# A change to a kernel

A Trainium2 kernel in raw Bass. Each change is traced through the code before it is run; then its result is given, and at the end why.

## The inputs

From the reference program:

~~~python
kernel_name = 'mk_gps_d2_gnn_r32_ce4fe8'
~~~

The reference program's inputs, by name, type and shape:

~~~text
x: float32 [3125, 256]
src: int32 [53125]
dst: int32 [53125]
L0_gnn_weight: float32 [256, 256]
L0_gnn_bias: float32 [256]
L0_mix_Wqkv: float32 [768, 256]
L0_mix_bqkv: float32 [768]
L0_mix_Wproj: float32 [256, 256]
L0_mix_bproj: float32 [256]
L0_mix_temperature: float32 [1, 8, 1, 1]
L0_ffn_attention_mask: float32 [8, 1, 1, 128]
L0_ffn_wr: float32 [256, 1]
L0_ffn_br: float32 [1]
L0_ffn_w1: float32 [256, 1024]
L0_ffn_b1: float32 [1024]
L0_ffn_w2: float32 [1024, 256]
L0_ffn_b2: float32 [256]
L1_gnn_Wq: float32 [256, 256]
L1_gnn_Wk: float32 [256, 256]
L1_gnn_Wv: float32 [256, 256]
L1_gnn_Wo_w: float32 [256, 256]
L1_gnn_Wo_b: float32 [256]
L1_gnn_ln1_g: float32 [256]
L1_gnn_ln1_b: float32 [256]
L1_gnn_ln2_g: float32 [256]
L1_gnn_ln2_b: float32 [256]
L1_gnn_ffn_w1: float32 [256, 512]
L1_gnn_ffn_b1: float32 [512]
L1_gnn_ffn_w2: float32 [512, 256]
L1_gnn_ffn_b2: float32 [256]
L1_mix_Wq: float32 [256, 8, 256]
L1_mix_bq: float32 [8, 256]
L1_mix_Wk: float32 [256, 8, 256]
L1_mix_bk: float32 [8, 256]
L1_mix_Wv: float32 [256, 8, 256]
L1_mix_bv: float32 [8, 256]
L1_mix_Wo: float32 [8, 256, 256]
L1_mix_bo: float32 [256]
L1_mix_proj: float32 [256, 256]
L1_mix_W1: float32 [256, 256]
L1_mix_bias1: float32 [256]
L1_mix_W2: float32 [256, 256]
L1_mix_bias2: float32 [256]
L1_mix_g1: float32 [256]
L1_mix_beta1: float32 [256]
L1_mix_g2: float32 [256]
L1_mix_beta2: float32 [256]
L1_ffn_W1: float32 [256, 1024]
L1_ffn_b1: float32 [1024]
L1_ffn_Wg: float32 [1024, 8]
L1_ffn_bg: float32 [8]
L1_ffn_Wd: float32 [8, 1024, 256]
L1_ffn_bd: float32 [8, 256]
~~~

## The kernel

This version passes the check below. Parts that the changes do not touch are left out, as marked.

~~~python
from contextlib import ExitStack
import numpy as np
import concourse.bass as bass
from concourse import mybir
F32 = mybir.dt.float32
I32 = mybir.dt.int32
ALU = mybir.AluOpType
ACT = mybir.ActivationFunctionType
AX = mybir.AxisListType
P = 125
T = 25
N = P * T
# ... lines 13 to 15 left out
D = 256
# ... lines 17 to 72 left out
    def sb(self, name, shape, dt=F32):
        self.core.count += 1
        return self.stack.enter_context(self.nc.sbuf_tensor(f"{name}_{self.core.count}", shape, dt))
# ... lines 76 to 81 left out
    def sem(self, name):
        self.core.count += 1
        self.sems.append(self.stack.enter_context(self.nc.semaphore(f"{name}_{self.core.count}")))
        return self.sems[-1]
def node_rows(table):
    return table.rearrange("(p j) d -> p j d", p=P)
def row(vector, n):
    return vector.rearrange("(a d) -> a d", a=1).broadcast_to([n, vector.shape[0]])
# ... lines 90 to 94 left out
def node_stats(k, s, eps, var_ready, sd_ready):
# ... lines 96 to 105 left out
    v.tensor_scalar(k.RSTD[:], k.MV[:, :, 1], eps, None, ALU.add).then_inc(var_ready, 1)
    v.wait_ge(sd_ready, 1)
# ... lines 108 to 164 left out
def stage_edges(k, firstrow):
    nc, a = k.nc, k.a
    with k.scope() as s:
# ... lines 168 to 175 left out
        before = s.sb("before", [EP, EP])
# ... lines 177 to 179 left out
        x_loaded = s.sem("x_loaded")
        loaded, none, wide_ready, rows_ready = s.sem("loaded"), s.sem("none"), s.sem("wide_ready"), s.sem("rows_ready")
        with nc.Block() as block:
            @block.sync
            def _(sp):
# ... lines 185 to 193 left out
                sp.dma_start(k.X, node_rows(a["x"])).then_inc(x_loaded, 16)
                sp.wait_ge(loaded, 112)
                sp.wait_ge(x_loaded, 16)
# ... lines 197 to 203 left out
            def _(v):
# ... lines 205 to 210 left out
                v.tensor_copy(wide[:, 1, :], dstf[:, TE - 1:TE].to_broadcast([EP, EP])).then_inc(wide_ready, 1)
# ... lines 212 to 234 left out
def stage_weights0(k, s0, W):
    nc, a = k.nc, k.a
    with k.scope() as s:
# ... lines 238 to 240 left out
        loaded, turned, taken = s.sem("loaded"), s.sem("turned"), s.sem("taken")
        with nc.Block() as block:
            @block.sync
            def _(sp):
# ... lines 245 to 247 left out
                sp.dma_start(s0.bias[:], row(a["L0_mix_bqkv"], P)).then_inc(loaded, 16)
                sp.dma_start(s0.second[:], a["c_second"]).then_inc(loaded, 16)
                sp.dma_start(s0.fac[:], row(a["L0_mix_temperature"], P)).then_inc(loaded, 16)
                sp.dma_start(s0.bsum[:, 0, :], row(a["L0_gnn_bias"], P)).then_inc(loaded, 16)
                sp.dma_start(s0.bsum[:, 1, :], row(a["L0_mix_bproj"], P)).then_inc(loaded, 16)
# ... lines 253 to 275 left out
CW = 16
STEPS = TE // CW
SUBS = ((0, 4), (4, 8), (8, 12), (12, 16))
class EdgeSums:
    def __init__(self, k, s, table, run, G):
        self.k, self.nc, self.table, self.G = k, k.nc, table, G
# ... lines 282 to 296 left out
    def sync(self, sp):
        with sp.Fori(0, STEPS) as n:
            for s, (lo, hi) in enumerate(SUBS):
                sp.wait_ge(self.summed, 4 * n + s + 5)
                sp.dma_start(self.run[:, bass.ds(n * CW + lo, hi - lo), :], self.G[:, lo:hi, :]).then_inc(self.out[s], 16)
# ... lines 302 to 306 left out
    def sub(self, v, n, s):
        lo, hi = SUBS[s]
        G, k = self.G, self.k
# ... lines 310 to 317 left out
def stage_layer0_mix(k, s0):
# ... lines 319 to 322 left out
    with k.scope() as s:
# ... lines 324 to 337 left out
        G = s.sb("G", [EP, CW, D])
        KVP = s.ps("KVP", [128, HH + 1, 512])
        PT = s.ps("PT", [128, 2, 512])
        PS, PY, PYT, PO = KVP[0:V1, 0:2, 0:4 * P], KVP[0:P, 2, :], KVP[:, 3, :], KVP[0:P, 4, :]
        sem = s.sem
# ... lines 343 to 350 left out
        with nc.Block() as block:
# ... lines 352 to 358 left out
            def _(v):
# ... lines 360 to 365 left out
                def scaled(part, i, h0, nh, item, at=0):
# ... lines 367 to 373 left out
                    v.tensor_reduce(nr, sq, AX.X, ALU.add).then_inc(norm_ready, 1)
# ... lines 375 to 401 left out
                for half in range(2):
                    constant_features(KEYS[2])
                    for i in range(ITERS):
                        j = half * ITERS + i
                        for b in range(B):
# ... lines 407 to 410 left out
                            if b == 0:
                                v.wait_ge(v_free, j + 1)
                                v.tensor_tensor(VV[:, :, 1:V1].rearrange("p (b h) d -> p b h d", b=B),
                                                five(2, i, half * HH, HH).rearrange("p b (h d) -> p b h d", h=HH),
                                                bias(2, half * HH, HH).rearrange("p (h d) -> p h d", h=HH).unsqueeze(1)
                                                .to_broadcast([P, B, HH, DH]), ALU.add).then_inc(v_ready, 1)
# ... lines 417 to 443 left out
                def add(i, b):
                    n = i * B + b
                    v.wait_ge(out_ready, n + 1)
                    v.tensor_tensor(k.X[:, n, :], PO[:, 0:D], k.X[:, n, :], ALU.add).then_inc(out_free, 1)
# ... lines 448 to 601 left out
def stage_layer0_nodes(k, s0):
    nc, a = k.nc, k.a
    with k.scope() as s:
        base = s.sb("base", [EP, P])
        G = k.QKV[:, :, 0:D]
        GM = s.sb("GM", [EP, B, P])
        bias = s.sb("bias", [P, D])
        PS = s.ps("PS", [P, 8, 512])
        sem = s.sem
        loaded, open_ready, sums_ready, sums_used = (sem(x) for x in ("loaded", "open_ready", "sums_ready", "sums_used"))
# ... lines 612 to 650 left out
def stage_normalise(k, eps, XNT=None, ranked=None, XN=None, tables=None, W=None, KEPT=None, beside=None):
    nc, a = k.nc, k.a
    with k.scope() as s:
        s.stat = s.sb("stat", [P, B, 6])
        s.mv = s.sb("mv", [P, B, 2])
# ... lines 656 to 674 left out
        sem = s.sem
        loaded, var_ready, sd_ready = sem("loaded"), sem("var_ready"), sem("sd_ready")
# ... lines 677 to 683 left out
        with nc.Block() as block:
            @block.sync
            def _(sp):
                for m, (w, _) in enumerate(tables if tables and load_w else ()):
                    sp.dma_start(W[:, :, m * D:(m + 1) * D], chunks(w)).then_inc(loaded, 16)
                if ranked:
                    sp.dma_start(wr[:], row(a["L0_ffn_wr"].rearrange("d o -> (d o)"), P)).then_inc(loaded, 16)
                    sp.dma_start(br[:], row(a["L0_ffn_br"], P)).then_inc(loaded, 16)
# ... lines 692 to 707 left out
            def _(v):
# ... lines 709 to 713 left out
                with v.Fori(0, ITERS) as i:
                    for b in range(B):
# ... lines 716 to 718 left out
                        v.tensor_scalar(XS[:, b, :], k.X[:, n, :], k.MV[:, n, 0:1], k.RSTD[:, bass.ds(n, 1)],
                                        ALU.subtract, ALU.mult).then_inc(rows_ready, 1)
# ... lines 721 to 760 left out
            def _(act):
# ... lines 762 to 765 left out
                act.wait_ge(var_ready, 1)
                nc.scalar.activation(k.SD[:], k.RSTD[:], ACT.Sqrt).then_inc(sd_ready, 1)
# ... lines 768 to 793 left out
            def _(pool):
# ... lines 795 to 797 left out
                if XN is not None or ranked:
                    with pool.Fori(0, ITERS) as i:
                        for b in range(B):
                            n = i * B + b
                            pool.wait_ge(rows_ready, n + 1)
                            if ranked:
                                nc.gpsimd.tensor_tensor(k.X[:, n, :], k.X[:, n, :], XS[:, b, :], ALU.add).then_inc(rows_kept, 1)
                            else:
                                nc.gpsimd.tensor_copy(XN[:, n, 0:D], XS[:, b, :]).then_inc(rows_kept, 1)
# ... lines 807 to 811 left out
class Selection:
# ... lines 813 to 817 left out
        self.after = s.sb("after", [P, P])
        self.loaded, self.ties_ready, self.before_ready = s.sem("ranks_loaded"), s.sem("ties_ready"), s.sem("before_ready")
    def sync(self, sp):
        sp.dma_start(self.wrow[:], row(self.k.weights.rearrange("n d -> (n d)"), P)).then_inc(self.loaded, 16)
# ... lines 822 to 853 left out
def stage_layer0_ffn(k, f, XNT):
    nc, a = k.nc, k.a
    with k.scope() as s:
# ... lines 857 to 864 left out
        PS = s.ps("PS", [P, 512])
        selection = Selection(k, f, s, PS)
        sem = s.sem
        loaded, h_ready, h_free, ht_ready, ht_free, y_ready, y_free, y_kept, go, y_biased = (sem(x) for x in (
            "loaded", "h_ready", "h_free", "ht_ready", "ht_free", "y_ready", "y_free", "y_kept", "go", "y_biased"))
        with nc.Block() as block:
            @block.sync
            def _(sp):
# ... lines 873 to 876 left out
                sp.dma_start(b2[:], row(a["L0_ffn_b2"], P)).then_inc(loaded, 16)
# ... lines 878 to 920 left out
            def _(pool):
                pool.wait_ge(loaded, 64)
                with pool.Fori(0, ITERS) as i:
# ... lines 924 to 926 left out
                    nc.gpsimd.tensor_tensor(rows, rows, b2[:].unsqueeze(1).to_broadcast([P, B, D]), ALU.add).then_inc(y_biased, 1)
# ... lines 928 to 940 left out
def stage_gate(k, r, XNT, XN):
    nc, a = k.nc, k.a
    with k.scope() as s:
# ... lines 944 to 948 left out
        after = s.sb("after", [P, P])
# ... lines 950 to 968 left out
        PS = s.ps("PS", [128, 512])
        sem = s.sem
# ... lines 971 to 975 left out
        NL = 16 * 7
        with nc.Block() as block:
            @block.sync
            def _(sp):
# ... lines 980 to 982 left out
                sp.dma_start(bg[:], row(a["L1_ffn_bg"], P)).then_inc(loaded, 16)
# ... lines 984 to 990 left out
                sp.wait_ge(loaded, NL)
                sp.wait_ge(cleared, 16 * (SLOTS // SG))
            @block.gpsimd
            def _(pool):
# ... lines 995 to 997 left out
                for n in range(T):
                    nc.gpsimd.indirect_dma_start(out=k.by_expert, out_offset=bass.IndirectOffsetOnAxis(ap=r.pos[:, n:n + 1], axis=0),
                                                 in_=XN[:, n, 0:D], in_offset=None).then_inc(scattered, 16)
# ... lines 1001 to 1034 left out
            def _(act):
                act.sem_inc(h_free, 4)
                act.sem_inc(ht_free, 4)
                act.wait_ge(loaded, NL)
# ... lines 1039 to 1053 left out
            def _(v):
                v.memset(zeros[:], 0.0).then_inc(zeroed, 1)
                v.memset(ones[:], 1.0)
                v.wait_ge(loaded, NL)
# ... lines 1058 to 1066 left out
                v.tensor_tensor(lg[:], lg[:], bcast(one[:], NE), ALU.subtract).then_inc(shifted, 1)
# ... lines 1068 to 1084 left out
                v.tensor_reduce(cnt[:], key[:].rearrange("p t e -> p e t"), AX.X, ALU.add).then_inc(counted, 1)
# ... lines 1086 to 1137 left out
        sem = s.sem
# ... lines 1139 to 1251 left out
def stage_combine(k, r, out):
    nc = k.nc
    with k.scope() as s:
# ... lines 1255 to 1257 left out
        with nc.Block() as block:
# ... lines 1259 to 1273 left out
            def _(sp):
                for g in range(ITERS):
                    sp.wait_ge(x_ready, g + 1)
                    sp.dma_start(node_rows(out)[:, g * B:(g + 1) * B, :], k.X[:, g * B:(g + 1) * B, :]).then_inc(stored, 16)
# ... lines 1278 to 1291 left out
def stage_layer1_rows(k, XN, XNT):
    nc, a = k.nc, k.a
    with k.scope() as s:
        s.stat = s.sb("stat", [P, B, 6])
        s.mv = s.sb("mv", [P, B, 2])
# ... lines 1297 to 1305 left out
        sem = s.sem
        loaded, var_ready, sd_ready, w_ready, kept = (sem(x) for x in ("loaded", "var_ready", "sd_ready", "w_ready", "kept"))
# ... lines 1308 to 1311 left out
        with nc.Block() as block:
            @block.sync
            def _(sp):
                for m, w in enumerate((a["L1_gnn_Wq"], a["L1_gnn_Wk"], a["L1_gnn_Wv"])):
                    sp.dma_start(W[:, :, m * D:(m + 1) * D], chunks(w)).then_inc(loaded, 16)
                    sp.dma_start(WL[:, m * D:(m + 1) * D], row(w[UNIT:D, :].rearrange("o d -> (o d)"), 128)).then_inc(loaded, 16)
                sp.dma_start(node_rows(k.xkept), k.X).then_inc(kept, 16)
# ... lines 1319 to 1330 left out
            def _(v):
# ... lines 1332 to 1341 left out
                with v.Fori(0, ITERS) as i:
                    for b in range(B):
# ... lines 1344 to 1346 left out
                        v.tensor_scalar(XS[:, b, 0:UNIT], k.X[:, n, 0:UNIT], k.MV[:, n, 0:1], k.RSTD[:, bass.ds(n, 1)],
                                        ALU.subtract, ALU.mult).then_inc(rows_ready, 1)
# ... lines 1349 to 1373 left out
            def _(act):
# ... lines 1375 to 1377 left out
                act.wait_ge(var_ready, 1)
                nc.scalar.activation(k.SD[:], k.RSTD[:], ACT.Sqrt).then_inc(sd_ready, 1)
# ... lines 1380 to 1399 left out
            def _(pool):
                pool.sem_inc(rows_kept, B)
                with pool.Fori(0, ITERS) as i:
                    for b in range(B):
                        n = i * B + b
                        pool.wait_ge(rows_ready, n + 1)
                        nc.gpsimd.tensor_copy(XN[:, n, :], XS[:, b, :]).then_inc(rows_kept, 1)
def piece_at(slot):
    return max(0, min(STEPS1 * PIECES1, (slot - 8) * 4 // 5))
class Edges1:
    def __init__(self, k, s):
# ... lines 1411 to 1415 left out
        self.S = s.sb("scores", [EP, H, S1])
# ... lines 1417 to 1419 left out
        self.M = s.sb("maxima", [EP, H, S1])
# ... lines 1421 to 1423 left out
        self.ends = s.sb("ends", [EP, H, EP])
# ... lines 1425 to 1458 left out
    def begin(self, v):
        v.memset(self.MK[:], 0.0)
        v.memset(self.M[:], 0.0)
# ... lines 1462 to 1467 left out
    def piece(self, v, e):
# ... lines 1469 to 1475 left out
        if part == 1:
            v.tensor_reduce(self.S[:, :, 1:S1].rearrange("p h t -> p t h"), Q.rearrange("p t (h d) -> p t h d", h=H),
                            AX.X, ALU.add).then_inc(self.q_used, 1)
            v.tensor_scalar(self.S[:, :, 0], self.M[:, :, S1 - 1], self.same(n), None, ALU.mult)
            v.tensor_copy(self.MK[:, 0:H * S1].rearrange("p (h t) -> p h t", t=S1)[:, :, 1:S1],
                          self.same(n, 0, CW1).unsqueeze(1).to_broadcast([EP, H, CW1]))
            v.drain()
        if part == 2:
            scores = self.S[:].rearrange("p h t -> p (h t)")
# ... lines 1485 to 1487 left out
            v.tensor_tensor(self.M[:].rearrange("p h t -> p (h t)"), self.F[:], self.R[:], ALU.max)
            v.drain()
            v.tensor_tensor(self.S[:], self.S[:], self.M[:], ALU.subtract).then_inc(self.less, 1)
            v.tensor_copy(KV[:, :, D - H:D], self.M[:, :, 1:S1].rearrange("p h t -> p t h"))
        if part == 3:
# ... lines 1493 to 1495 left out
            v.tensor_tensor(r, r, self.E[:, :, 1:S1].rearrange("p h t -> p t h").unsqueeze(3).to_broadcast([EP, CW1, H, V1]),
# ... lines 1497 to 1513 left out
    def exps(self, act, n):
        act.wait_ge(self.less, n + 1)
        self.nc.scalar.activation(self.E[:], self.S[:], ACT.Exp, scale=SCALE1).then_inc(self.weighed, 1)
    def tails(self, v, PS):
        k = self.k
        last = self.rows_of(STEPS1 - 1)[:, CW1 - 1, :].rearrange("p (h e) -> p h e", e=V1)
        tail = self.M[:, :, S1 - 1]
        v.tensor_tensor(self.ends[:], k.IDENT[:].unsqueeze(1).to_broadcast([EP, H, EP]), bcast(tail, EP), ALU.mult
                        ).then_inc(self.ends_ready, 1)
        v.wait_ge(self.ends_spread, 1)
        for q in range(2):
            v.tensor_tensor(self.masked[:, 4 * q:4 * q + 4, :], PS[:, q, :].rearrange("p (h n) -> p h n", h=4),
                            k.GROUP[:].unsqueeze(1).to_broadcast([EP, 4, EP]), ALU.mult)
        v.drain()
        v.tensor_reduce(self.GMX[:], self.masked[:], AX.X, ALU.max)
        v.drain()
        v.tensor_tensor(self.TE_[:], tail, self.GMX[:], ALU.subtract).then_inc(self.tail_less, 1)
# ... lines 1531 to 1534 left out
    def tails_spread(self, pe, PS):
        pe.wait_ge(self.ends_ready, 1)
        for q in range(2):
            ins = self.nc.tensor.matmul(PS[:, q, :], self.ones[:], self.ends[:, 4 * q:4 * q + 4, :], start=True, stop=True)
# ... lines 1539 to 1542 left out
def stage_layer1_mix(k, XN, XNT):
    nc, a = k.nc, k.a
    with k.scope() as s:
# ... lines 1546 to 1552 left out
        M = [s.sb(f"M{j}", [128, KC, 512]) for j in range(3)]
# ... lines 1554 to 1556 left out
        PHI = [s.sb(f"PHI{b}", [P, KD]) for b in range(4)]
        PQT = [s.sb(f"PQT{b}", [128, 2, P]) for b in range(4)]
        squares = s.sb("squares", [P, KD])
        sq = s.sb("sq", [P, 4])
# ... lines 1561 to 1566 stand in the diff
        TP = s.ps("TP", [128, 2, 512])
        sem = s.sem
        fixed, begun, proj_turned, proj_ready = (sem(x) for x in ("fixed", "begun", "proj_turned", "proj_ready"))
        raw_loaded = {m: sem("loaded_" + m) for m in "qkvo"}
# ... lines 1571 to 1574 left out
        pqt_ready, o_ready, up_free = sem("pqt_ready"), sem("o_ready"), sem("up_free")
# ... lines 1576 to 1587 left out
        with nc.Block() as block:
            @block.sync
            def _(sp):
                def load(m, h):
# ... lines 1592 to 1594 left out
                        sp.wait_ge(w_turned, preps(m, h - 1))
                    if m == "o":
                        sp.dma_start(RAW[m][:], a["L1_mix_Wo"].rearrange("h (c p) n -> h p c n", p=128)[h]).then_inc(raw_loaded[m], 16)
                    else:
# ... lines 1599 to 1604 stand in the diff
                        sp.dma_start(bias[:, m, :, c], x.rearrange("h (c p) -> c p h", p=128)[c],
                                     allow_slow_non_contiguous=True).then_inc(fixed, 16)
                for m in "qvo":
                    load(m, 0)
                load("k", 1)
                loads = 1
                for n in range(STEPS1):
                    edges.keep(sp, n)
                    if loads < H and piece_at(HEAD * (loads - 1) + T + 5) < (n + 1) * PIECES1:
                        for m in "qvo":
                            load(m, loads)
                        if loads + 1 < H:
                            load("k", loads + 1)
                        loads += 1
# ... lines 1619 to 1623 left out
            def _(pe):
# ... lines 1625 to 1631 left out
                def prep_products(m, h, j):
# ... lines 1633 to 1635 left out
                    for c in range(KC):
                        for kc in range(KC):
                            nc.tensor.matmul(UP[:, 0, c * KD:c * KD + KD], WT[:, kc, c * 128:c * 128 + 128], PJ[:, kc, :],
                                             start=(kc == 0), stop=(kc == KC - 1))
                    for c in range(KC):
                        for kc in range(KC):
                            ins = nc.tensor.transpose(UP[:, 1, c * KD + kc * 128:c * KD + kc * 128 + 128],
                                                      WT[:, kc, c * 128:c * 128 + 128], k.IDENT[:])
                    ins.then_inc(prod_ready, 1)
                def values_out(h):
# ... lines 1646 to 1648 left out
                    for c in range(KC):
                        for kc in range(KC):
                            ins = nc.tensor.matmul(UP[:, 0, c * D:c * D + D], WT[:, kc, c * 128:c * 128 + 128], RAW["o"][:, kc, :],
                                                   start=(kc == 0), stop=(kc == KC - 1))
                    ins.then_inc(prod_ready, 1)
                def kernels(g):
# ... lines 1655 to 1659 left out
                    for c in range(KC):
                        ins = nc.tensor.matmul(ZU[0:P, g % 3, :], XNT[:, c, n * P:n * P + P], M[g // T % 3][:, c, :],
                                               start=(c == 0), stop=(c == KC - 1))
                    ins.then_inc(zu_ready, 1)
                def key_sums(g):
# ... lines 1665 to 1668 left out
                    for c in range(KC):
                        ins = nc.tensor.matmul(AP[:, c, :], XN[:, n, c * 128:c * 128 + 128], PHI[g % 4][:],
# ... lines 1671 to 1680 left out
                def keys_out(h):
                    pe.wait_ge(at_ready, h + 1)
                    pe.wait_ge(vo_ready, h + 1)
                    for r in range(2):
                        for c in range(KC):
                            ins = nc.tensor.matmul(UP[:, r, 0:D + 1], AT[:, c, r * 128:r * 128 + 128], WVO[:, c, :],
                                                   start=(c == 0), stop=(c == KC - 1))
                    ins.then_inc(ko_ready, 1)
                def outputs(q):
                    if q % T == 0:
                        pe.wait_ge(ko_kept, q // T + 1)
                    pe.wait_ge(pqt_ready, q + 1)
                    if q >= 2:
                        pe.wait_ge(up_free, q - 1)
                    for r in range(2):
# ... lines 1696 to 1702 stand in the diff
                                                  PR[:, r, kc * 128:kc * 128 + 128], k.IDENT[:])
                ins.then_inc(proj_turned, 1)
                prep_turn("k", 0)
                pe.wait_ge(proj_ready, 1)
                prep_products("k", 0, 0)
                for g in range(TILES + OUT):
# ... lines 1709 to 1717 left out
                    if g < TILES:
# ... lines 1719 to 1722 left out
                        if i == Q_PROD:
                            if h:
                                pe.wait_ge(up_free, h * T)
# ... lines 1726 to 1738 left out
            def _(act):
                def keep_products(m, h, j):
                    act.wait_ge(prod_ready, preps(m, h))
                    nc.scalar.activation(M[j % 3][:, :, KD:512], UP[:, 0, :].rearrange("p (c m) -> p c m", c=KC), ACT.Copy)
                    nc.scalar.activation(M[j % 3][:, :, 0:KD], UP[:, 1, :].rearrange("p (c m) -> p c m", c=KC), ACT.Copy
                                         ).then_inc(m_ready, 1)
                def keep_values(h):
                    act.wait_ge(prod_ready, preps("v", h))
                    nc.scalar.activation(WVO[:, :, 0:D], UP[:, 0, :].rearrange("p (c d) -> p c d", c=KC), ACT.Copy
# ... lines 1748 to 1759 left out
                def keep_turned(g, q):
                    act.wait_ge(phi_used, g + 1)
                    if q >= 4:
                        act.wait_ge(o_ready, q - 3)
# ... lines 1764 to 1770 left out
                def keep_keys(h):
                    act.wait_ge(ko_ready, h + 1)
                    nc.scalar.activation(KO[:], UP[:, :, 0:D + 1], ACT.Copy).then_inc(ko_kept, 1)
# ... lines 1774 to 1798 left out
            def _(v):
                def turned_weights(m, h):
# ... lines 1801 to 1807 left out
                    v.tensor_tensor(WT[:], w, bcast(last_row[:], D), ALU.subtract)
# ... lines 1809 to 1811 left out
                def add(q):
                    h, n = q // T, q % T
                    z = rz[:, q % 2:q % 2 + 1]
                    v.wait_ge(o_ready, q + 1)
# ... lines 1816 to 1822 stand in the diff
                v.memset(AP[:], 0.0)
                v.memset(epsb[:], EPS_ATT)
                v.memset(WVO[:, :, D], 0.0)
                v.drain().then_inc(a_zeroed, 1)
                v.tensor_copy(WVO[:, KC - 1, D:D + 1], k.IDENT[:, 127:128])
                v.tensor_reduce(epsum[:], XNT[:], AX.X, ALU.add)
                v.drain()
                v.tensor_scalar(epsum[:], epsum[:], EPS_ATT, None, ALU.mult)
                edges.begin(v)
# ... lines 1832 to 1838 stand in the diff
                    if query(g - ADD) is not None:
                        add(query(g - ADD))
                    if g < TILES:
                        if i == Q_TURN + 1:
# ... lines 1843 to 1856 left out
class Path:
    def __init__(self, k, s, name, nh, func, turned, hidden, result, w1, bias1, w2, bias2, g1, be1, g2):
# ... lines 1859 to 1861 left out
        sb, sem = (lambda x, *r: s.sb(name + x, *r)), (lambda x: s.sem(name + x))
# ... lines 1863 to 1866 left out
        self.bcol = sb("bcol", [128, KC])
        self.vec = sb("vec", [P, 4, D])
        self.S = sb("S", [P, RING, D])
        self.NH = sb("NH", [P, RING, D])
# ... lines 1871 to 1877 stand in the diff
        (self.bias_ready, self.w_ready, self.s_ready, self.n_ready, self.turned, self.rt_ready, self.h_ready, self.ht_ready,
         self.o_ready, self.o_free, self.res_ready, self.n2_ready, self.added) = (sem(x) for x in (
             "bias_ready", "w_ready", "s_ready", "n_ready", "turned", "rt_ready", "h_ready", "ht_ready", "o_ready", "o_free",
             "res_ready", "n2_ready", "added"))
        self.loads = 9
    def sync(self, sp, loaded):
        small = dict(allow_slow_non_contiguous=True)
        sp.dma_start(self.W1[:], chunks(self.w1)).then_inc(loaded, 16)
        sp.dma_start(self.b1[:], self.bias1.rearrange("(c p) -> p c", p=128), **small).then_inc(loaded, 16)
        sp.dma_start(self.gcol[:], self.g1.rearrange("(c p) -> p c", p=128), **small).then_inc(loaded, 16)
        sp.dma_start(self.bcol[:], self.be1.rearrange("(c p) -> p c", p=128), **small).then_inc(loaded, 16)
        for m, x in enumerate((self.g1, self.be1, self.g2, self.bias2)):
            sp.dma_start(self.vec[:, m, :], row(x, P)).then_inc(loaded, 16)
# ... lines 1891 to 1903 left out
    def statistics(self, v, src, mv, which):
        v.bn_stats(self.stat[:, which, :], src)
        v.drain()
        v.bn_aggr(mv, self.stat[:, which, :])
    def first_norm(self, v, t, mv, rstd):
        NH = self.NH[:, t % RING, :]
        if t >= RING:
            v.wait_ge(self.turned, t - RING + 1)
            v.wait_ge(self.res_ready, t - RING + 1)
        v.tensor_scalar(NH, self.S[:, t % RING, :], mv[:, 0:1], rstd, ALU.subtract, ALU.mult).then_inc(self.n_ready, 1)
    def second_sum(self, v, t, mv):
        v.wait_ge(self.o_ready, t + 1)
        v.wait_ge(self.res_ready, t + 1)
        v.tensor_tensor(self.S2[:], self.OP, self.RES[:, t % RING, :], ALU.add).then_inc(self.o_free, 1)
        v.drain()
        self.statistics(v, self.S2[:], mv, 1)
# ... lines 1920 to 1926 stand in the diff
        if t >= RING:
            pool.wait_ge(self.o_free, t - RING + 1)
        self.nc.gpsimd.tensor_tensor(RES, self.NH[:, t % RING, :], self.vec[:, 0, :], ALU.mult)
        pool.drain()
# ... lines 1931 to 1940 stand in the diff
            ins = self.nc.tensor.transpose(self.TR[:, c * P:c * P + P], self.NH[:, t % RING, c * 128:c * 128 + 128],
                                           self.k.IDENT[0:P, 0:P])
        ins.then_inc(self.turned, 1)
# ... lines 1944 to 1954 left out
    def result(self, pe, t):
        pe.wait_ge(self.ht_ready, t + 1)
        if t:
            pe.wait_ge(self.o_free, t)
        for c in range(self.nh):
            ins = self.nc.tensor.matmul(self.OP, self.HT[:, t % 2, c, :], self.W2[:, c, :], start=(c == 0), stop=(c == self.nh - 1))
        ins.then_inc(self.o_ready, 1)
# ... lines 1962 to 1967 left out
    def activate(self, act, t):
        act.wait_ge(self.h_ready, t + 1)
        if t >= 2:
            act.wait_ge(self.o_ready, t - 1)
# ... lines 1972 to 1974 left out
RING = 3
LATE = 8
def stage_posts(k, XN):
    nc, a = k.nc, k.a
    with k.scope() as s:
        PS = s.ps("PS", [128, 8, 512])
        TS, WB, TM = PS[0:P, 0, 0:D], PS[0:P, 1, 0:D], PS[:, 2, 0:KC * P]
        M = Path(k, s, "M_", 2, ACT.Relu, TM, PS[:, 3, :], PS[0:P, 4, 0:D], a["L1_mix_W1"], a["L1_mix_bias1"],
                 a["L1_mix_W2"], a["L1_mix_bias2"], a["L1_mix_g1"], a["L1_mix_beta1"], a["L1_mix_g2"])
        G = Path(k, s, "G_", 4, ACT.Gelu, PS[:, 5, 0:KC * P], PS[:, 6, :], PS[0:P, 7, 0:D], a["L1_gnn_ffn_w1"],
# ... lines 1985 to 1989 left out
        GM = s.sb("GM", [EP, T, P])
        A = s.sb("A", [P, T, RW])
        MX = s.sb("MX", [P, T, H])
# ... lines 1993 to 2017 stand in the diff
        with nc.Block() as block:
# ... lines 2019 to 2029 stand in the diff
                sp.wait_ge(x_loaded, 16)
            @block.gpsimd
            def _(pool):
                def gather(n):
                    nc.gpsimd.indirect_dma_start(out=A[:, n, :], out_offset=None, in_=k.run,
                                                 in_offset=bass.IndirectOffsetOnAxis(ap=k.LAST[:, n:n + 1], axis=0)
                                                 ).then_inc(rows, 16)
                def mixed_rows(t):
# ... lines 2038 to 2050 stand in the diff
                pool.wait_ge(loaded, NL)
                mixed_rows(0)
                mixed_rows(1)
                pool.wait_ge(folded, 1)
                for slot in range(SLOTS1):
                    g = slot - LATE
                    for n in range(3 + 4 * slot, min(T, 7 + 4 * slot)):
                        gather(n)
                    if tile(slot + 2):
# ... lines 2060 to 2076 stand in the diff
                def tail_rows(n):
                    if n:
                        pe.wait_ge(ts_free, n)
                    nc.tensor.matmul(TS, GM[:, n, :], k.RLAST[:, 0:D], start=True, stop=True).then_inc(ts_ready, 1)
                def turn_messages(n):
                    pe.wait_ge(msg_ready, n + 1)
                    for c in range(KC):
                        ins = nc.tensor.transpose(TM[:, c * P:c * P + P], MSG[:, n % 2, c * 128:c * 128 + 128], k.IDENT[0:P, 0:P])
                    ins.then_inc(msg_turned, 1)
                def messages_out(n):
                    pe.wait_ge(mt_ready, n + 1)
                    if n:
                        pe.wait_ge(first_ready, n)
                    for c in range(KC):
                        ins = nc.tensor.matmul(WB, MT[:, n % 2, c, :], WO[:, c, :], start=(c == 0), stop=(c == KC - 1))
                    ins.then_inc(wo_ready, 1)
                pe.wait_ge(loaded, NL)
                M.fold_tensor(pe)
                G.fold_tensor(pe)
                for slot in range(SLOTS1):
                    g = slot - LATE
# ... lines 2098 to 2102 left out
                    if tile(slot - 2):
                        M.result(pe, slot - 2)
                    if tile(g - 2):
                        messages_out(g - 2)
                    if tile(g - 5):
                        G.result(pe, g - 5)
                    if tile(slot):
                        if g >= 2:
                            pe.wait_ge(mt_ready, g - 1)
                        if slot:
                            pe.wait_ge(M.rt_ready, slot)
                        M.turn(pe, slot)
# ... lines 2115 to 2118 left out
                    if tile(g - 4):
                        G.hidden(pe, g - 4)
                    if tile(slot - 1):
                        M.hidden(pe, slot - 1)
                    if tile(g - 3):
                        if g > 3:
                            pe.wait_ge(G.rt_ready, g - 3)
                        G.turn(pe, g - 3)
                    if tile(g - 1):
                        pe.wait_ge(M.rt_ready, min(slot + 1, T))
                        if g > 1:
                            pe.wait_ge(mt_ready, g - 1)
                        turn_messages(g - 1)
            @block.scalar
            def _(act):
                def keep_messages(n):
                    act.wait_ge(msg_turned, n + 1)
                    if n >= 2:
                        act.wait_ge(wo_ready, n - 1)
                    nc.scalar.activation(MT[:, n % 2], TM.rearrange("p (c n) -> p c n", c=KC), ACT.Copy).then_inc(mt_ready, 1)
                for slot in range(-1, SLOTS1):
                    g = slot - LATE
                    if tile(slot):
                        M.keep_turned(act, slot)
                    if tile(g - 4):
                        G.activate(act, g - 4)
                    if tile(slot - 1):
                        M.activate(act, slot - 1)
                    if tile(g - 3):
                        G.keep_turned(act, g - 3)
                    if tile(g - 1):
                        keep_messages(g - 1)
                    if slot == LATE - 1:
                        act.wait_ge(less_ready, 1)
                        nc.scalar.activation(EE[:], EE[:], ACT.Exp, scale=SCALE1).then_inc(exp_ready, 1)
                    act.wait_ge(var_ready, slot + 2)
                    nc.scalar.activation(sd[:], var[:], ACT.Sqrt).then_inc(sd_ready, 1)
            @block.vector
            def _(v):
                def message_shares():
# ... lines 2159 to 2163 left out
                    v.tensor_tensor(EE[:, 0], here, MX[:], ALU.subtract)
                    v.tensor_tensor(EE[:, 1], tail, MX[:], ALU.subtract)
# ... lines 2166 to 2176 left out
                    v.tensor_tensor(DN[:, 0], DN[:, 0], k.HAS[:].unsqueeze(2).to_broadcast([P, T, H]), ALU.mult)
# ... lines 2178 to 2181 left out
                def messages(n):
                    own = A[:, n, H:RW].rearrange("p (h e) -> p h e", e=V1)[:, :, 1:V1]
                    v.wait_ge(ts_ready, n + 1)
                    v.tensor_tensor(TB[:].rearrange("p (h d) -> p h d", h=H), TS.rearrange("p (h d) -> p h d", h=H),
                                    bcast(EE[:, 1, n, :], DH), ALU.mult).then_inc(ts_free, 1)
                    v.tensor_tensor(TA[:].rearrange("p (h d) -> p h d", h=H), own, bcast(EE[:, 0, n, :], DH), ALU.mult)
                    if n >= 2:
                        v.wait_ge(msg_turned, n - 1)
                    v.drain()
# ... lines 2191 to 2205 stand in the diff
                v.tensor_tensor(ends[:, 0, :], ends[:, 0, :], ends[:, 1, :], ALU.add)
                v.drain().then_inc(folded, 1)
                M.fold_vector(v)
                v.memset(MV[:], 1.0)
# ... lines 2210 to 2212 left out
                for slot in range(-1, SLOTS1):
                    g = slot - LATE
                    v.drain()
                    if tile(slot - 2):
                        M.second_sum(v, slot - 2, MV[:, 1, :])
                    if tile(g - 2):
                        graph_first(g - 2)
                    if tile(g - 5):
                        G.second_sum(v, g - 5, MV[:, 3, :])
                    if tile(slot + 1):
                        mixed_first(slot + 1)
                    if slot == LATE - 1:
                        message_shares()
                    v.drain()
                    v.tensor_tensor(var[:], MV[:, :, 1], eps[:], ALU.add).then_inc(var_ready, 1)
                    if slot == -1:
                        G.fold_vector(v)
                    if slot == 0:
                        for n in range(T):
# ... lines 2232 to 2237 stand in the diff
                    if tile(slot - 2):
                        M.second_norm(v, slot - 2, MV[:, 1, :], var[:, 1:2])
                    if tile(g - 2):
                        G.first_norm(v, g - 2, MV[:, 2, :], var[:, 2:3])
                    if tile(g - 5):
                        G.second_norm(v, g - 5, MV[:, 3, :], var[:, 3:4])
                    if tile(slot + 1):
                        M.first_norm(v, slot + 1, MV[:, 0, :], var[:, 0:1])
def layer1_mix(k):
    with k.scope() as f:
        k.ACC = f.sb("ACC", [P, T, D])
        XN = f.sb("XN", [P, T, D])
        k.XL = f.sb("XL", [P, T])
        with k.scope() as g:
            XNT = g.sb("XNT", [128, KC, N])
            stage_layer1_rows(k, XN, XNT)
            stage_layer1_mix(k, XN, XNT)
        stage_posts(k, XN)
def program(nc, a, out):
    with ExitStack() as stack:
        k = Core(nc, a, stack)
        keep = stack.enter_context(k.scope())
        k.XB = keep.sb("X", [EP, T * D])
        k.X = k.XB[0:P, :].rearrange("p (t d) -> p t d", d=D)
        k.IDENT = keep.sb("IDENT", [128, 128])
        k.NODE = keep.sb("NODE", [P, T])
        k.MV = keep.sb("MV", [P, T, 2])
# ... lines 2265 to 2307 left out
        with k.scope() as r:
# ... lines 2309 to 2314 left out
            with k.scope() as f:
                XNT = f.sb("XNT", [128, KC, N])
                XN = f.sb("XN", [P, T, D + 1])
                stage_normalise(k, 1e-5, XNT, XN=XN)
                stage_gate(k, r, XNT, XN)
# ... lines 2320 to 2336 left out
~~~

## The check

Each version is built for the chip and then run in the instruction-level simulator with its race detector on. The run must end, and the outputs must be finite and agree with the reference within bounds. A version can fail by a data race, a semaphore race, a deadlock, NaN or inf, wrong values, a read of memory that it has not written, or a refusal by the build. The simulator fills memory that was never written with NaN and refuses most reads of bytes that still belong to an earlier tile.

## Change 1, to the kernel above

~~~diff
--- before.py
+++ after.py
@@ -1561,6 +1561,7 @@
         nb = s.sb("nb", [P, 4])
         rz = s.sb("rz", [P, 2])
         last_row = s.sb("last_row", [128, KC])
+        shift = s.sb("shift", [P, 2, D])
         ZU = s.ps("ZU", [128, 3, 512])
         AP = s.ps("AP", [128, KC, KD])
         UP = s.ps("UP", [128, 2, 512])
@@ -1599,6 +1600,8 @@
                         w = chunks(a["L1_mix_W" + m].rearrange("p h n -> p (h n)"))
                         sp.dma_start(RAW[m][:], w[:, :, h * KD:(h + 1) * KD]).then_inc(raw_loaded[m], 16)
                 sp.dma_start(PR[:], chunks(a["L1_mix_proj"])).then_inc(fixed, 16)
+                sp.dma_start(shift[:, 0, :], row(a["L1_mix_bo"], P)).then_inc(fixed, 16)
+                sp.dma_start(shift[:, 1, :], row(a["L1_gnn_Wo_b"], P)).then_inc(fixed, 16)
                 load("k", 0)
                 for m, x in enumerate((a["L1_mix_bq"], a["L1_mix_bk"], a["L1_mix_bv"])):
                     for c in range(KC):
@@ -1696,7 +1699,7 @@
                         ins = nc.tensor.matmul(UP[0:P, q % 2, 0:D + 1], PQT[q % 4][:, r, :], KO[:, r, :],
                                                start=(r == 0), stop=(r == 1))
                     ins.then_inc(o_ready, 1)
-                pe.wait_ge(fixed, 16 * 7)
+                pe.wait_ge(fixed, 16 * 9)
                 for kc in range(KC):
                     for r in range(2):
                         ins = nc.tensor.transpose(TP[:, 1, kc * KD + r * 128:kc * KD + r * 128 + 128],
@@ -1816,7 +1819,8 @@
                     v.reciprocal(z, UP[0:P, q % 2, D:D + 1])
                     v.drain()
                     if h == 0:
-                        v.tensor_scalar(k.ACC[:, n, :], UP[0:P, q % 2, 0:D], z, None, ALU.mult).then_inc(up_free, 1)
+                        v.scalar_tensor_tensor(k.ACC[:, n, :], UP[0:P, q % 2, 0:D], z, shift[:, 0, :], ALU.mult, ALU.add
+                                               ).then_inc(up_free, 1)
                     else:
                         v.scalar_tensor_tensor(k.ACC[:, n, :], UP[0:P, q % 2, 0:D], z, k.ACC[:, n, :], ALU.mult, ALU.add
                                                ).then_inc(up_free, 1)
@@ -1832,7 +1836,8 @@
                 v.sem_inc(begun, 1)
                 v.wait_ge(proj_turned, 1)
                 v.tensor_scalar(PJ[:].rearrange("p c m -> p (c m)"), TP[:, 1, :], QSCALE, None, ALU.mult).then_inc(proj_ready, 1)
-                v.wait_ge(fixed, 16 * 7)
+                v.wait_ge(fixed, 16 * 9)
+                v.tensor_tensor(shift[:, 0, :], shift[:, 0, :], shift[:, 1, :], ALU.subtract)
                 turned_weights("k", 0)
                 for g in range(TILES + ADD):
                     h, i = g // HEAD, g % HEAD
@@ -1871,7 +1876,7 @@
         self.RES = sb("RES", [P, RING, D])
         self.S2 = sb("S2", [P, D])
         self.N2 = sb("N2", [P, RING, D])
-        self.GAIN = sb("GAIN", [P, D])
+        self.R2 = sb("R2", [P, RING])
         self.RT = sb("RT", [128, 2, KC, P])
         self.HT = sb("HT", [128, 2, nh, P])
         self.stat = sb("stat", [P, 2, 6])
@@ -1920,7 +1925,9 @@
     def second_norm(self, v, t, mv, rstd):
         if t >= RING:
             v.wait_ge(self.added, t - RING + 1)
-        v.tensor_scalar(self.N2[:, t % RING, :], self.S2[:], mv[:, 0:1], rstd, ALU.subtract, ALU.mult).then_inc(self.n2_ready, 1)
+        v.tensor_copy(self.R2[:, t % RING:t % RING + 1], rstd)
+        v.scalar_tensor_tensor(self.N2[:, t % RING, :], self.S2[:], mv[:, 0:1], self.vec[:, 2, :], ALU.subtract, ALU.mult
+                               ).then_inc(self.n2_ready, 1)
     def residual(self, pool, t):
         RES = self.RES[:, t % RING, :]
         pool.wait_ge(self.n_ready, t + 1)
@@ -1931,10 +1938,8 @@
         self.nc.gpsimd.tensor_tensor(RES, RES, self.vec[:, 1, :], ALU.add).then_inc(self.res_ready, 1)
     def add(self, pool, t):
         pool.wait_ge(self.n2_ready, t + 1)
-        self.nc.gpsimd.tensor_tensor(self.GAIN[:], self.N2[:, t % RING, :], self.vec[:, 2, :], ALU.mult).then_inc(self.added, 1)
-        pool.drain()
-        self.nc.gpsimd.tensor_tensor(self.k.X[:, t, :], self.k.X[:, t, :], self.GAIN[:], ALU.add)
-        pool.drain()
+        self.nc.gpsimd.scalar_tensor_tensor(self.k.X[:, t, :], self.N2[:, t % RING, :], self.R2[:, t % RING:t % RING + 1],
+                                            self.k.X[:, t, :], ALU.mult, ALU.add).then_inc(self.added, 1)
     def turn(self, pe, t):
         pe.wait_ge(self.n_ready, t + 1)
         for c in range(KC):
@@ -1993,25 +1998,23 @@
         EE = s.sb("EE", [P, 2, T, H])
         DN = s.sb("DN", [P, 2, T, H])
         wob = s.sb("wob", [P, D])
-        bo = s.sb("bo", [P, D])
         ends = s.sb("ends", [P, 2, D])
         TA = s.sb("TA", [P, D])
         TB = s.sb("TB", [P, D])
         MSG = s.sb("MSG", [P, 2, D])
         MT = s.sb("MT", [128, 2, KC, P])
-        XB = s.sb("XB", [P, RING, D])
         MV = s.sb("MV", [P, 4, 2])
         eps = s.sb("eps", [P, 4])
         var = s.sb("var", [P, 4])
         sd = s.sb("sd", [P, 4])
         sem = s.sem
-        var_ready, sd_ready = sem("var_ready"), sem("sd_ready")
+        var_ready, sd_ready, wob_loaded = sem("var_ready"), sem("sd_ready"), sem("wob_loaded")
         loaded, x_loaded, folded, restored, open_ready, ws_ready, less_ready, exp_ready, shares = (sem(x) for x in (
             "loaded", "x_loaded", "folded", "restored", "open_ready", "ws_ready", "less_ready", "exp_ready", "shares"))
-        ts_ready, ts_free, msg_ready, msg_turned, mt_ready, wo_ready, xb_ready, first_ready = (sem(x) for x in (
-            "ts_ready", "ts_free", "msg_ready", "msg_turned", "mt_ready", "wo_ready", "xb_ready", "first_ready"))
+        ts_ready, ts_free, msg_ready, msg_turned, mt_ready, wo_ready, first_ready, ended = (sem(x) for x in (
+            "ts_ready", "ts_free", "msg_ready", "msg_turned", "mt_ready", "wo_ready", "first_ready", "ended"))
         rows = s.gather_sem("rows")
-        NL = 16 * (M.loads + G.loads + 6)
+        NL = 16 * (M.loads + G.loads + 5)
         SLOTS1 = T + LATE + 6
         def tile(n):
             return 0 <= n < T
@@ -2019,11 +2022,10 @@
             @block.sync
             def _(sp):
                 sp.dma_start(base[:], a["c_base"]).then_inc(loaded, 16)
-                sp.dma_start(bo[:], row(a["L1_mix_bo"], P)).then_inc(loaded, 16)
+                sp.dma_start(wob[:], row(a["L1_gnn_Wo_b"], P)).then_inc(wob_loaded, 16)
                 M.sync(sp, loaded)
                 G.sync(sp, loaded)
                 sp.dma_start(WO[:], chunks(a["L1_gnn_Wo_w"])).then_inc(loaded, 16)
-                sp.dma_start(wob[:], row(a["L1_gnn_Wo_b"], P)).then_inc(loaded, 16)
                 sp.dma_start(ends[:, 0, :], row(a["L1_mix_beta2"], P)).then_inc(loaded, 16)
                 sp.dma_start(ends[:, 1, :], row(a["L1_gnn_ln2_b"], P)).then_inc(loaded, 16)
                 sp.dma_start(k.X, node_rows(k.xkept)).then_inc(x_loaded, 16)
@@ -2038,13 +2040,7 @@
                     S = M.S[:, t % RING, :]
                     if t >= RING:
                         pool.wait_ge(M.n_ready, t - RING + 1)
-                    nc.gpsimd.tensor_tensor(S, k.ACC[:, t, :], XN[:, t, :], ALU.add)
-                    pool.drain()
-                    nc.gpsimd.tensor_tensor(S, S, bo[:], ALU.add).then_inc(M.s_ready, 1)
-                def graph_base(n):
-                    if n >= RING:
-                        pool.wait_ge(first_ready, n - RING + 1)
-                    nc.gpsimd.tensor_tensor(XB[:, n % RING, :], XN[:, n, :], wob[:], ALU.add).then_inc(xb_ready, 1)
+                    nc.gpsimd.tensor_tensor(S, k.ACC[:, t, :], XN[:, t, :], ALU.add).then_inc(M.s_ready, 1)
                 for n in range(3):
                     gather(n)
                 pool.wait_ge(restored, 1)
@@ -2060,17 +2056,13 @@
                         mixed_rows(slot + 2)
                     if tile(slot):
                         M.residual(pool, slot)
-                    if tile(g):
-                        graph_base(g)
                     if tile(g - 2):
                         G.residual(pool, g - 2)
                     if slot == 3:
-                        pool.wait_ge(x_loaded, 16)
+                        pool.wait_ge(ended, 1)
                     if tile(slot - 3):
                         M.add(pool, slot - 3)
                     if tile(g - 6):
-                        nc.gpsimd.tensor_tensor(k.X[:, g - 6, :], k.X[:, g - 6, :], ends[:, 0, :], ALU.add)
-                        pool.drain()
                         G.add(pool, g - 6)
             @block.tensor
             def _(pe):
@@ -2191,15 +2183,16 @@
                     v.tensor_tensor(MSG[:, n % 2, :], TA[:], TB[:], ALU.add).then_inc(msg_ready, 1)
                 def graph_first(n):
                     v.wait_ge(wo_ready, n + 1)
-                    v.wait_ge(xb_ready, n + 1)
-                    v.tensor_tensor(G.S[:, n % RING, :], WB, XB[:, n % RING, :], ALU.add).then_inc(first_ready, 1)
+                    v.tensor_tensor(G.S[:, n % RING, :], WB, XN[:, n, :], ALU.add).then_inc(first_ready, 1)
                     v.drain()
                     G.statistics(v, G.S[:, n % RING, :], MV[:, 2, :], 0)
                 def mixed_first(t):
                     v.wait_ge(M.s_ready, t + 1)
                     M.statistics(v, M.S[:, t % RING, :], MV[:, 0, :], 0)
                 v.tensor_copy(XN[:, :, UNIT], k.XL[:])
-                v.drain().then_inc(restored, 1)
+                v.wait_ge(wob_loaded, 16)
+                v.drain()
+                v.tensor_tensor(XN[:], XN[:], wob[:].unsqueeze(1).to_broadcast([P, T, D]), ALU.add).then_inc(restored, 1)
                 v.wait_ge(loaded, NL)
                 for path in (M, G):
                     v.tensor_tensor(path.vec[:, 1, :], path.vec[:, 1, :], path.vec[:, 3, :], ALU.add)
@@ -2232,6 +2225,9 @@
                             v.tensor_scalar(GM[:, n, :], base[:], k.OPEN[:, n:n + 1], None, ALU.is_equal).then_inc(open_ready, 1)
                     if tile(g):
                         messages(g)
+                    if slot == 2:
+                        v.wait_ge(x_loaded, 16)
+                        v.tensor_tensor(k.X, k.X, ends[:, 0, :].unsqueeze(1).to_broadcast([P, T, D]), ALU.add).then_inc(ended, 1)
                     v.wait_ge(sd_ready, slot + 2)
                     v.reciprocal(var[:], sd[:])
                     v.drain()
~~~

### Trace

1. Hunks in order.
   - Mix stage: new SBUF tensor `shift` [P, 2, D].
   - Mix sync queue: two DMAs into `shift`, each adding 16 to `fixed`.
   - Mix PE: the `fixed` wait goes from 16*7 to 16*9.
   - Mix `add`: at h == 0 ACC receives UP*z + `shift[:, 0, :]`.
   - Mix vector: its `fixed` wait goes to 16*9, then an in-place subtract in `shift`.
   - Path: `GAIN` [P, D] goes, `R2` [P, RING] comes.
   - `second_norm`: a copy into `R2`, then N2 = (S2 - mean) * vec[2].
   - `Path.add`: one GpSimd `scalar_tensor_tensor` into k.X; `added` moves onto it.
   - Posts: `bo`, `XB` and `xb_ready` go; `wob_loaded` and `ended` come; NL's constant goes from 6 to 5.
   - Posts sync: the `bo` load goes, and the `wob` load moves to `wob_loaded`.
   - Pool: `mixed_rows` is one add, `graph_base` goes, and slot 3 waits on `ended`.
   - Vector: `graph_first` reads XN, XN += wob before `restored`, and k.X += ends[0] at slot 2.

2. `fixed` in the mix stage. Does 16*9 match the loads? PR gives 1. The loop `for m, x in enumerate(...)` over three biases and `range(KC)` gives 3*2 = 6, with KC = 2 as the two 128-wide chunks of D = 256 show. The old total is 7 and the two `shift` rows make 9, or 144. Both printed waits ask 144, so this count agrees.

3. `shift` bytes. Both halves are loaded before `fixed` reaches 144, and the subtract follows `v.wait_ge(fixed, 16 * 9)`. Could the first `add(q)` read `shift[:, 0, :]` stale on the same engine? `add` has `v.reciprocal(z, ...)` and then `v.drain()` immediately before the read, so the subtract has finished. The operands are legal: UP is the only PSUM tensor input, `z` is a pointer scalar in SBUF, and `shift` is in SBUF. Growth is 2 KiB per partition; the stage's total cannot be formed from the printed lines.

4. Algebra. ACC now carries bo - wob once, from h == 0 only. XN later carries +wob. `mixed_rows` forms ACC + XN, in which wob cancels and bo remains. `graph_first` forms WB + XN, which includes wob. Both equal the former sums.

5. `R2`. For t = 0, 1, 2 there is no wait. For t = 3, `added` >= 1 is awaited before the copy into slot 0, and `added` now sits on the instruction that reads N2[0] and R2[0], so reuse is guarded. For t = 24 the wait is 22, that is, after add(21). Does `n2_ready`, attached to the following Vector instruction, cover the copy? The Vector queue is strict FIFO by the Trainium skill's TensorE page, so the later instruction's finish follows the copy's. The rstd source `var` is written by `reciprocal`, then drained. Result: (S2 - mean)*gain*rstd + X, the former value reordered.

6. `Path.add` on GpSimd: N2, R2 and X are all SBUF, so the no-PSUM rule is met. Whether the builder accepts `scalar_tensor_tensor` on this engine, the Trainium skill does not say. X[:, t] is written by M.add at slot t+3 and again by G.add at slot t+14. Between them `residual` runs with its `pool.drain()`, for either path, so the second read sees the first write.

7. XN in posts. `v.tensor_copy(XN[:, :, UNIT], ...)`, then the wait on `wob_loaded` 16, then `v.drain()`, then the big add with `restored`. Exactly one DMA increments `wob_loaded`. Pool waits on `restored` before any mixed row. The vector's own later reads in `graph_first` follow many drains. The removed `xb_ready` wait has no remaining printed user.

8. k.X and `ended`. Vector at slot 2 waits on x_loaded 16 and adds ends[0] into every tile. `ends[:, 0, :]` was combined with ends[1] before `v.drain().then_inc(folded, 1)`. Pool waits on `ended` in slot 3, ahead of M.add(0). Could that be a cycle? Vector at slot 2 needs nothing from Pool's M.add(0): `second_norm` first asks `added` at t = 3, slot 5. No cycle arises here.

9. `loaded` and NL. Which DMAs increment `loaded` now? Before the change the sync queue issued, outside the two paths: base, bo, WO, wob, ends[0], ends[1], which is six, matching the old `+ 6`. After the change: base, WO, ends[0], ends[1], which is four. `bo` is deleted, and `wob` now has `.then_inc(wob_loaded, 16)`. The constant is `NL = 16 * (M.loads + G.loads + 5)`.

10. Could a path supply the missing 16? `self.loads = 9`. The printed part of `Path.sync` shows W1, b1, gcol, bcol and four vec rows, eight in all, and W2 must be loaded too; some of its lines are left out. With nine each, the old total was 16*(9+9+6) = 384 = old NL. The new total is 16*(18+4) = 352 and the new NL is 16*(18+5) = 368. `Path.sync` is untouched, so a surplus load there would have to have existed already, with the old wait then met before all loads landed. The old six-for-six agreement speaks against it. The other queues printed here issue only gathers, on `rows`.

11. Following the shortfall. `loaded` stops at 352. Vector gets through the XN add, increments `restored`, then stands at `v.wait_ge(loaded, NL)` for 368. Pool issues three gathers, passes `restored`, then stands at `pool.wait_ge(loaded, NL)`. PE stands at `pe.wait_ge(loaded, NL)` before `M.fold_tensor`. Scalar, in slot -1, waits on `var_ready` 1, which Vector only raises after its NL wait. Sync issues all its loads, passes x_loaded and finishes. No engine left can raise `loaded`.

12. Weighing. The mix-stage additions, R2 reuse, the XN fold and the `ended` handshake all close on printed lines. GpSimd's acceptance of the fused instruction and the mix stage's space are lesser build risks. The NL constant dropped by one while two DMAs left `loaded`; this holds on every schedule and is reached at the start of `stage_posts`. The forecast is a hang with Vector, Pool and PE waiting for 368 against 352.

Verdict before the run: it deadlocks (chance of passing: 3 in 100).

### Result

The version was refused by the build.

~~~text
ValueError: I-21676: Engine Pool is invalid for TensorScalarPtr instruction. Must be DVE. A scalar_tensor_tensor runs only on the Vector engine (DVE), and the compiler refuses the program. Use nc.vector.scalar_tensor_tensor
  line 2251, in layer1_mix: stage_posts(k, XN)
  line 2033, in stage_posts: @block.gpsimd
  line 2064, in _: M.add(pool, slot - 3)
  line 1941, in add: self.nc.gpsimd.scalar_tensor_tensor(self.k.X[:, t, :], self.N2[:, t % RING, :], self.R2[:, t % RING:t % RING + 1],
~~~

## Trying a fix

The build says that a `scalar_tensor_tensor` becomes TensorScalarPtr, which runs only on the Vector engine. The change put one on GpSimd in `Path.add`; the trace left this acceptance open. The call path is `M.add(pool, slot - 3)`, and `G.add` uses the same method. A repair that keeps the sum on GpSimd has to give X + N2*R2 there without that instruction, with `added` raised only after N2 and R2 are read. Two `tensor_tensor` instructions with a drain between them do so: the first scales N2 in place by the broadcast R2 column, so `GAIN` stays deleted and the gain stays on Vector. Steps 9 to 11 also hold behind this refusal: `bo` and `wob` left `loaded`, so 9 + 9 + 4 loads give 352 while NL is 368. The constant has to be 4.

~~~diff
--- before.py
+++ after.py
@@ -1939,6 +1939,8 @@
     def add(self, pool, t):
         pool.wait_ge(self.n2_ready, t + 1)
-        self.nc.gpsimd.scalar_tensor_tensor(self.k.X[:, t, :], self.N2[:, t % RING, :], self.R2[:, t % RING:t % RING + 1],
-                                            self.k.X[:, t, :], ALU.mult, ALU.add).then_inc(self.added, 1)
+        N2 = self.N2[:, t % RING, :]
+        self.nc.gpsimd.tensor_tensor(N2, N2, self.R2[:, t % RING:t % RING + 1].to_broadcast([P, D]), ALU.mult)
+        pool.drain()
+        self.nc.gpsimd.tensor_tensor(self.k.X[:, t, :], self.k.X[:, t, :], N2, ALU.add).then_inc(self.added, 1)
     def turn(self, pe, t):
         pe.wait_ge(self.n_ready, t + 1)
@@ -2015,5 +2017,5 @@
             "ts_ready", "ts_free", "msg_ready", "msg_turned", "mt_ready", "wo_ready", "first_ready", "ended"))
         rows = s.gather_sem("rows")
-        NL = 16 * (M.loads + G.loads + 5)
+        NL = 16 * (M.loads + G.loads + 4)
         SLOTS1 = T + LATE + 6
         def tile(n):
~~~

GpSimd already runs `tensor_tensor` with a broadcast operand in this kernel, and the drain orders the scaled N2 before its read. `added` follows both reads, so Vector cannot refill the slot early. NL becomes 352, likely the exact total, since the W2 load is left out. No tensor is added, and the traceback lies past the allocations of both stages. The main remaining risk is how the race detector treats the R2 copy, which is signalled only by the next Vector instruction. Chance of passing: 82 in 100.

The patched version passed the check.

The run confirms that the build takes both `tensor_tensor` instructions on GpSimd and that the check passes with them and NL at 352; no chip ran it. The patch cures the fault and gives up the single fused Pool instruction for two with a drain. That 352 is the exact total still rests on the W2 loads, which are left out of the printed code. The NL hunk was not tested alone, so the hang at 368 is not proven by a run.

## Why change 1 failed

An instruction must be one that its engine accepts, whatever memory its operands lie in; for this one, the build's message gives the rule. Before the change `Path.add` used only `tensor_tensor` on GpSimd, and the printed `scalar_tensor_tensor` in the mix stage was on `v`. The second fault, inferred from the counts and not run by itself, has its own rule: a wait's count must not exceed the increments that can arrive. Before the change `+ 6` matched the six loads outside the two paths.

On a chip. The build refuses this version, so no program exists and nothing reaches a chip.

The trace in hindsight. Step 6 quoted the right instruction, but of its legality it checked only that the operands avoid PSUM. It then left open whether the engine takes it, and step 12 ranked that as a lesser build risk. A refusal by the build comes before any wait can hang, so the verdict of a deadlock named the wrong failure.

The diff showed the warning sign: Pool's printed elementwise work had been `tensor_tensor` and `tensor_copy`, and the Trainium skill discusses `scalar_tensor_tensor` among the Vector instructions (VectorE: DVE Perf Modes).

Steps 9 to 11 found a second fault by arithmetic, which the refusal kept from running. The patched version mends it too.

Step 5 reached a conclusion that the passing run does not contradict.

To carry over. When a change gives an engine an instruction that it did not run before, check that the build accepts that instruction on that engine before tracing any semaphore. Here, `scalar_tensor_tensor` is Vector-only.
